# A change to a kernel

A Trainium2 kernel in raw Bass. Each change is traced through the code before it is run; then its result is given, and at the end why.

## The inputs

The reference program's inputs, by name, type and shape:

~~~text
x: float32 [2, 512, 512]
ctx_1024: float32 [2, 8192, 512]
mask_SxS2_bk0: bool [512, 8192]
L0_xattn_Wq: float32 [512, 512]
L0_xattn_bq: float32 [512]
L0_xattn_Wk: float32 [512, 512]
L0_xattn_bk: float32 [512]
L0_xattn_Wv: float32 [512, 512]
L0_xattn_bv: float32 [512]
L0_attn_W_dq: float32 [512, 128]
L0_attn_W_uq: float32 [128, 512]
L0_attn_W_dkv: float32 [512, 128]
L0_attn_W_uk: float32 [128, 512]
L0_attn_W_uv: float32 [128, 512]
L0_attn_W_o: float32 [512, 512]
L0_ffn_sim_matrix: float32 [512, 16]
L0_ffn_gates: float32 [16]
L0_ffn_q_proj: float32 [16, 512, 128]
L0_ffn_k_proj: float32 [16, 512, 128]
L0_ffn_v_proj: float32 [16, 512, 128]
L0_ffn_o_proj: float32 [16, 128, 512]
~~~

## The kernel

This version passes the check below. Parts that the changes do not touch are left out, as marked.

~~~python
from contextlib import ExitStack
import concourse.bass as bass
from concourse import mybir
F32 = mybir.dt.float32
F32R = mybir.dt.float32r
I32 = mybir.dt.int32
U8 = mybir.dt.uint8
ALU = mybir.AluOpType
ACT = mybir.ActivationFunctionType
AX = mybir.AxisListType
P = 128
B, S, D = 2, 512, 512
KEYS = 8192
NT = B * S // P
QT = S // P
DC = D // P
# ... lines 17 to 19 left out
NH, DK = 16, 32
DCQ = 128
E, H = 16, 128
EPS = 1e-5
BIG = 1e30
LOWEST = -3e38
# ... lines 26 to 29 left out
    def sb(self, name, shape, dt=F32):
        return self.ctx.enter_context(self.nc.sbuf_tensor(name, shape, dt))
    def sem(self, name):
        return self.ctx.enter_context(self.nc.semaphore(name))
def chained(eng, sem):
    count = [0]
    def link(ins):
        count[0] += 1
        ins.then_inc(sem, 1)
        eng.wait_ge(sem, count[0])
    return link
def apart(eng, waited):
    eng.sem_inc(waited, 1)
def layernorm_stats(dve, link, x, stats, mv, varp, rows_ready=None):
# ... lines 44 to 48 left out
        ins = dve.bn_aggr(mv[:, t, :], stats[:, t, :])
    link(ins)
    return dve.tensor_scalar(varp[:], mv[:, :, 1], EPS, None, ALU.add)
def queries(nc, T, io):
    with ExitStack() as ctx:
        m = Mem(nc, ctx)
        ps, x, ident = T["ps"], T["x"], T["ident"]
        wThi, wTlo = T["ghi"], T["glo"]
        xn = T["acc"]
        mask = m.sb("mask_rows", [P, 2, KEYS], U8)
        wraw, wvraw = m.sb("wraw", [P, 2, DC, D]), m.sb("wv_raw", [P, DC, D])
        Mhi, Mlo = m.sb("M_hi", [P, DC, D], F32R), m.sb("M_lo", [P, DC, D], F32R)
        xnThi, xnTlo = m.sb("xnT_hi", [P, DC, B * S], F32R), m.sb("xnT_lo", [P, DC, B * S], F32R)
        brows, dot, colsum = m.sb("bias_rows", [P, 2, D]), m.sb("dot", [P, D]), m.sb("colsum", [P, 2 * DC])
        wgcol, bb = m.sb("g_bias", [P, DC]), m.sb("bb", [P, 1])
        chl = m.sb("wqbk_halves", [P, DC, 2], F32R)
        cpair, csum = m.sb("c_pair", [P, NT, 2]), m.sb("c_sum", [P, NT])
        stats, mv = m.sb("stats", [P, NT, 6]), m.sb("mv", [P, NT, 2])
        varp, std, rstd = (m.sb(n, [P, NT]) for n in ("varp", "std", "rstd"))
        red, act_f = m.sb("red", [P, QT, NB]), m.sb("act_f", [P, NB])
# ... lines 69 to 75 stand in the diff
        mask_in = [m.sem("mask_in0"), m.sem("mask_in1")]
        ones_set, ident_set = m.sem("ones_set"), m.sem("ident_set")
        pool_step, dve_step = m.sem("a_pool_step"), m.sem("a_dve_step")
        var_ready, std_ready, xn_ready = m.sem("var_ready"), m.sem("std_ready"), m.sem("xn_ready")
# ... lines 80 to 86 left out
        with nc.Block() as block:
            @block.sync
            def _(sp):
                sp.dma_start(wraw[:, 0], io["Wq"].rearrange("(c p) e -> p c e", p=P)).then_inc(w_in[0], 16)
                sp.dma_start(x[:], io["x"].rearrange("b (t p) d -> p (b t) d", p=P)).then_inc(x_in, 16)
                sp.dma_start(wraw[:, 1], io["Wk"].rearrange("(c p) e -> p c e", p=P)).then_inc(w_in[1], 16)
                for i, n in enumerate(("bq", "bk")):
                    sp.dma_start(brows[:, i], io[n].rearrange("(a d) -> a d", a=1).to_broadcast([P, D])).then_inc(b_in, 16)
                sp.dma_start(bv[:], io["bv"].rearrange("(a d) -> a d", a=1).to_broadcast([P, D])).then_inc(bv_in, 16)
# ... lines 96 to 106 left out
            def _(pool):
                link = chained(pool, pool_step)
                link(pool.memset(ident[:], 0.0))
                pool.affine_select(out=ident[:], in_=ident[:], compare_op=ALU.not_equal, fill=1.0, base=0,
                                   pattern=[[-1, P]], channel_multiplier=1).then_inc(ident_set, 1)
                link(pool.memset(lower[:], 0.0))
                link(pool.affine_select(out=lower[:], in_=lower[:], compare_op=ALU.is_ge, fill=1.0, base=0,
# ... lines 114 to 125 stand in the diff
                pool.wait_ge(wv_in, 16)
                link(pool.tensor_copy(T["Wvhi"][:], wvraw[:]))
                pool.tensor_tensor(T["Wvlo"][:], wvraw[:], T["Wvhi"][:].bitcast(F32), ALU.subtract).then_inc(pool_step, 1)
            @block.scalar
            def _(act):
                def weights_hi(i):
                    act.wait_ge(w_turned, i + 1)
                    act.copy(wThi[:, i // 2, (i % 2) * 512:(i % 2) * 512 + 512], ps[:, i % 2]).then_inc(w_hi, 1)
# ... lines 134 to 139 left out
                for i in range(DC):
                    act.wait_ge(m_ready, i + 1)
                    act.activation(Mhi[:, i], ps[:, 2 + i % 2], ACT.Copy, scale=XSCALE).then_inc(m_hi, 1)
                    for t in (2 * i, 2 * i + 1):
                        act.wait_ge(x_turned, t + 1)
                        act.copy(xnThi[:, :, t * P:(t + 1) * P], ps[:, t % 2].rearrange("p (c r) -> p c r", c=DC)).then_inc(x_hi, 1)
                act.wait_ge(bias_ready, 1)
                for i in range(2 * DC):
                    half, j = divmod(i, DC)
                    act.wait_ge(g_ready, i + 1)
                    act.activation(T["ghi"][:, j, half * 512:half * 512 + 512], ps[:, 5 + i % 2], ACT.Identity,
                                   bias=wgcol[:, j:j + 1], scale=1.0).then_inc(g_hi, 1)
            @block.vector
            def _(dve):
                link = chained(dve, dve_step)
                link(dve.memset(T["ones"][:], 1.0))
                def weights_lo(i):
                    dve.wait_ge(w_hi, i + 1)
                    at = slice((i % 2) * 512, (i % 2) * 512 + 512)
# ... lines 159 to 175 left out
                def dots(which):
                    for j in range(DC):
                        link(dve.tensor_tensor_reduce(out=dot[:], in0=wraw[:, 1 - which, j], in1=brows[:, which], scale=1.0,
                                                      scalar=0.0, op0=ALU.mult, op1=ALU.add,
                                                      accum_out=colsum[:, which * DC + j:which * DC + j + 1]))
# ... lines 181 to 183 left out
                for i in range(DC):
# ... lines 185 to 187 left out
                    for t in (2 * i, 2 * i + 1):
                        dve.wait_ge(x_hi, t + 1)
                        at = slice(t * P, (t + 1) * P)
# ... lines 191 to 291 left out
def cross_attention(nc, T, io):
    with ExitStack() as ctx:
        m = Mem(nc, ctx)
        ps, ident, ghi, glo, live = T["ps"], T["ident"], T["ghi"], T["glo"], T["live"]
# ... lines 296 to 303 left out
        p = m.sb("probs", [P, 2, KB])
        pThi = m.sb("probsT_hi", [P, 2, KB], F32R)
        pTlo = m.sb("probsT_lo", [P, 2, KB], F32R)
        rmax, mnew, nb, dm = (m.sb(n, [P, NT]) for n in ("rmax", "mnew", "nb", "dm"))
# ... lines 308 to 316 left out
        p_ready, corr_ready = m.sem("p_ready"), m.sem("corr_ready")
        pt_ready, pthi_ready, ptlo_ready = m.sem("pt_ready"), m.sem("pt_hi_ready"), m.sem("pt_lo_ready")
        pv_ready, acc_done, l_done = m.sem("pv_ready"), m.sem("acc_done"), m.sem("l_done")
        SCORE, PT, PV, TURN = 0, 2, 4, 6
# ... lines 321 to 335 left out
        with nc.Block() as block:
# ... lines 337 to 343 left out
                def load(r):
                    b = sp.value_load(live[0:1, bass.ds(r, 1)], min_val=0, max_val=NB - 1)
                    first = isinstance(r, int)
                    for s in range(B):
                        if not first:
                            sp.wait_ge(turned[s], r * DC + DC)
                            apart(sp, T["waited"])
                            sp.wait_ge(split[s], r * 2 + 2)
                            apart(sp, T["waited"])
                        sp.dma_start(raw[:, s], context[s, b]).then_inc(ctx_in[s], 16)
                        if s == 0:
                            if not first:
                                sp.wait_ge(bias_ready, r + 1)
                                apart(sp, T["waited"])
                            sp.dma_start(mask[:], masks[b]).then_inc(mblk_in, 16)
# ... lines 359 to 417 left out
                def value(r, u):
                    s = u // QT
                    if u % QT == 0:
                        pe.wait_ge(split[s], r * 2 + 2)
                    pe.wait_ge(ptlo_ready, r * NT + u + 1)
                    pe.wait_ge(acc_done, r * NT + u - 1)
                    n = 0
                    for k in range(KC):
                        for a, b in ((pThi, chi), (pTlo, chi), (pThi, clo)):
                            ins = pe.matmul(ps[:, PV + u % 2], a[:, u % 2, k * P:(k + 1) * P], b[:, s, k],
                                            start=n == 0, stop=n == 3 * KC - 1)
                            n += 1
                    ins.then_inc(pv_ready, 1)
# ... lines 431 to 454 left out
                def probs(r, u):
                    act.wait_ge(nb_ready, r * 2 * NT + 2 * u + 2)
                    if u == 0:
                        act.wait_ge(acc_done, r * NT)
                        act.wait_ge(l_done, r * NT)
                    act.activation(p[:, u % 2], p[:, u % 2], ACT.Exp, bias=nb[:, u:u + 1], scale=1.0,
                                   accum_out=rsum[:, u:u + 1]).then_inc(p_ready, 1)
                    act.activation(corr[:, u:u + 1], dm[:, u:u + 1], ACT.Exp).then_inc(corr_ready, 1)
# ... lines 463 to 478 left out
            def _(dve):
# ... lines 480 to 491 left out
                def row_max(r, u):
                    if u == 0:
                        dve.wait_ge(bias_ready, r + 1)
                        dve.wait_ge(corr_ready, r * NT)
                    dve.wait_ge(score_ready, r * NT + u + 1)
                    dve.wait_ge(pt_ready, r * NT + u - 1)
                    apart(dve, T["waited"])
                    dve.tensor_tensor_reduce(out=p[:, u % 2], in0=ps[:, SCORE + u % 2], in1=bias[:, u % QT],
                                             scale=1.0, scalar=LOWEST, op0=ALU.add, op1=ALU.max,
                                             accum_out=rmax[:, u:u + 1]).then_inc(score_read, 1)
                    dve.wait_ge(score_read, r * NT + u + 1)
                    dve.scalar_tensor_tensor(out=mnew[:, u:u + 1], in0=rmax[:, u:u + 1], scalar=c[:, u:u + 1],
                                             in1=m_run[:, u:u + 1], op0=ALU.add, op1=ALU.max).then_inc(m_step, 1)
                    dve.wait_ge(m_step, r * 2 * NT + 2 * u + 1)
                    dve.tensor_tensor(nb[:, u:u + 1], c[:, u:u + 1], mnew[:, u:u + 1], ALU.subtract).then_inc(nb_ready, 1)
                    dve.tensor_tensor(dm[:, u:u + 1], m_run[:, u:u + 1], mnew[:, u:u + 1],
                                      ALU.subtract).then_inc(nb_ready, 1)
                    dve.wait_ge(nb_ready, r * 2 * NT + 2 * u + 2)
                    dve.tensor_copy(m_run[:, u:u + 1], mnew[:, u:u + 1]).then_inc(m_step, 1)
                def probs_lo(r, u):
                    dve.wait_ge(pthi_ready, r * NT + u + 1)
                    dve.tensor_tensor(pTlo[:, u % 2], ps[:, PT + u % 2], pThi[:, u % 2].bitcast(F32),
                                      ALU.subtract).then_inc(ptlo_ready, 1)
                def accumulate(r, u):
                    dve.wait_ge(corr_ready, r * NT + u + 1)
                    dve.wait_ge(p_ready, r * NT + u + 1)
                    dve.scalar_tensor_tensor(out=l_run[:, u:u + 1], in0=l_run[:, u:u + 1], scalar=corr[:, u:u + 1],
                                             in1=rsum[:, u:u + 1], op0=ALU.mult, op1=ALU.add).then_inc(l_done, 1)
                    dve.wait_ge(pv_ready, r * NT + u + 1)
                    dve.scalar_tensor_tensor(out=acc[:, u], in0=acc[:, u], scalar=corr[:, u:u + 1],
                                             in1=ps[:, PV + u % 2], op0=ALU.mult, op1=ALU.add).then_inc(acc_done, 1)
# ... lines 523 to 534 left out
                for g in range(DC):
                    context_lo(1, 0, g)
                taken(dve, step)
def latents(nc, T, io):
# ... lines 539 to 545 stand in the diff
        wlo = [m.sb(f"W_{n}_lo", [P, D], F32R) for n in ("uq", "uk", "uv")]
        seen, lsum, linv, scale = (m.sb(n, [P, NT]) for n in ("seen", "lsum", "linv", "scale"))
        stats, mv = m.sb("stats2", [P, NT, 6]), m.sb("mv2", [P, NT, 2])
# ... lines 549 to 561 left out
        with nc.Block() as block:
            @block.gpsimd
            def _(pool):
                pool.wait_ge(T["weights_in"], T["weights_total"])
                for n, w in enumerate(("uq", "uk", "uv")):
                    pool.tensor_copy(whi[n][:], T[w][:]).then_inc(w_split, 1)
                    pool.wait_ge(w_split, 2 * n + 1)
                    pool.tensor_tensor(wlo[n][:], T[w][:], whi[n][:].bitcast(F32), ALU.subtract).then_inc(w_split, 1)
            @block.scalar
            def _(act):
                def acc_hi(t):
# ... lines 573 to 575 left out
                    act.copy(aThi[:, t % 2], ps[:, t % 2].rearrange("p (c r) -> p c r", c=DC)).then_inc(a_hi, 1)
# ... lines 577 to 587 left out
                for i in range(4):
                    half, which = divmod(i, 2)
# ... lines 590 to 599 left out
            def _(dve):
# ... lines 601 to 627 left out
                for i in range(4):
                    half, which = divmod(i, 2)
                    at = slice(half * 512, half * 512 + 512)
# ... lines 631 to 633 left out
                for n, (which, c, half) in enumerate(GROUPS):
                    at = slice(half * 512, half * 512 + 512)
                    dve.wait_ge(qk_hi, n + 1)
                    dve.tensor_tensor(T["qkT"][which][1][:, c, at], ps[:, n % 4], T["qkT"][which][0][:, c, at].bitcast(F32),
                                      ALU.subtract).then_inc(qk_lo, 1)
            @block.tensor
            def _(pe):
# ... lines 641 to 672 left out
                for i in range(4):
                    half, which = divmod(i, 2)
                    pe.wait_ge(x_copied, (half + 1) * QT)
                    if i >= 2:
                        pe.wait_ge(llo_ready, i - 1)
                    for d in range(DC):
                        at = slice(d * B * S + half * 512, d * B * S + half * 512 + 512)
# ... lines 680 to 684 left out
                for n, (which, c, half) in enumerate(GROUPS):
                    pe.wait_ge(llo_ready, 2 * half + which + 1)
                    if n >= 4:
                        pe.wait_ge(qk_lo, n - 3)
                    for k, (a, b) in enumerate(halves):
                        ins = pe.matmul(ps[:, n % 4], (whi, wlo)[a][which][:, c * P:(c + 1) * P],
                                        l[b][:, which, half * 512:half * 512 + 512], start=k == 0, stop=k == 2)
                    ins.then_inc(qk_ready, 1)
                    if n % 2:
                        t = n // 2
                        pe.wait_ge(llo_ready, 2 + 2 * (t // QT))
                        if t >= 2:
                            pe.wait_ge(val_copied, t - 1)
                        for k, (a, b) in enumerate(halves):
                            ins = pe.matmul(ps[:, 4 + t % 2], l[a][:, 1, t * P:(t + 1) * P], (whi, wlo)[b][2][:],
                                            start=k == 0, stop=k == 2)
# ... lines 701 to 934 stand in the diff
        m = Mem(nc, ctx)
        ps, x, ident, w, y = T["ps"], T["x"], T["ident"], T["w"], T["y"]
        oT = T["acc"][:].rearrange("p t d -> p (t d)").rearrange("p (c r) -> p c r", c=DC)
        inv, chunked = m.sb("sums_inv", [P, P]), m.sb("sums_inv_chunked", [P, DC, P])
        chunkh = [m.sb(f"sums_inv_{h}", [P, DC, P], F32R) for h in ("hi", "lo")]
        RING = 3
        oThi, oTlo = m.sb("oT_hi", [P, RING, DC, P], F32R), m.sb("oT_lo", [P, RING, DC, P], F32R)
        stats, mv = m.sb("stats3", [P, NT, 6]), m.sb("mv3", [P, NT, 2])
        varp, std, rstd = (m.sb(n, [P, NT]) for n in ("varp3", "std3", "rstd3"))
        xn = m.sb("xn3", [P, 2, D])
# ... lines 945 to 953 left out
        L, L2, key, sel1, sel2, put, on, g, ex = (m.sb(n, [P, NT, E]) for n in (
            "logits", "logits2", "key", "sel1", "sel2", "put", "on", "gated", "gate_exp"))
# ... lines 956 to 969 left out
        TURN, LOGITS, COLSQ, SPREAD, OUT = 0, 2, 3, 4, 6
# ... lines 971 to 973 left out
        def rows(a):
            return a[:].unsqueeze(2).to_broadcast([P, NT, E])
        def cols(a):
            return a[:].unsqueeze(1).to_broadcast([P, NT, E])
        with nc.Block() as block:
            @block.sync
            def _(sp):
# ... lines 981 to 994 left out
            def _(pool):
# ... lines 996 to 1170 left out
                def output(t):
                    pe.wait_ge(o_lo, t + 1)
                    if t >= 2:
                        pe.wait_ge(x_ready, t - 1)
                    o, wo, n = (oThi, oTlo), (T["Wohi"], T["Wolo"]), 0
                    for d in range(DC):
                        for a, b in halves:
                            ins = pe.matmul(ps[:, OUT + t % 2], o[a][:, t % RING, d], wo[b][:, d], start=n == 0,
                                            stop=n == 3 * DC - 1)
                            n += 1
                    ins.then_inc(out_ready, 1)
# ... lines 1182 to 1232 left out
def expert_attention(nc, T, io, out):
    SC = float(H) ** -0.5
# ... lines 1235 to 1237 left out
    with ExitStack() as ctx:
        m = Mem(nc, ctx)
        ps, x, ident, w, y = T["ps"], T["x"], T["ident"], T["w"], T["y"]
        qkT = m.sb("qkT", [P, 2, B * S])
        p, pT = m.sb("y_probs", [P, 2, S]), m.sb("y_probsT", [P, 2, S])
        rmax, nb, rsum, rinv = (m.sb("y_" + n, [P, NT]) for n in ("max", "nb", "sum", "inv"))
# ... lines 1244 to 1248 left out
        s_ready, r_ready, nb_ready, p_ready = m.sem("ys_ready"), m.sem("yr_ready"), m.sem("ynb_ready"), m.sem("yp_ready")
        pt_ready, pt_copied, pv_ready, o_ready = m.sem("ypt_ready"), m.sem("ypt_copied"), m.sem("ypv_ready"), m.sem("yo_ready")
        o_turned, o_hi, o_lo = m.sem("yo_turned"), m.sem("yo_hi"), m.sem("yo_lo")
        unit_ready, added, set_aside, aside_added = (m.sem(n) for n in ("unit_ready", "unit_added", "set_aside", "aside_added"))
        x_ready, stored = m.sem("x3_ready"), m.sem("stored")
        SCORE, TURN, PT, PV, UNIT = 0, 2, 3, 4, 5
        UNITS = [(2 * pair + i, e) for pair in range(NT // 2) for e in range(E) for i in range(2)]
# ... lines 1256 to 1267 left out
        with nc.Block() as block:
# ... lines 1269 to 1318 left out
                def unit(n):
                    t, e = UNITS[n]
                    if e == 0:
                        pe.wait_ge(o_lo, t + 1)
                        pe.wait_ge(qk_copied, 2 * B)
                    if n >= 3:
                        if by_act[n - 3]:
                            pe.wait_ge(set_aside, acts[n - 3])
                        else:
                            pe.wait_ge(added, dves[n - 3])
                    for i, (a, b) in enumerate(((ohi, T["ohi"]), (olo, T["ohi"]), (ohi, T["olo"]))):
                        ins = pe.matmul(ps[:, UNIT + n % 3], a[:, t], b[:, e], start=i == 0, stop=i == 2)
                    ins.then_inc(unit_ready, 1)
                schedule(round_, unit)
            @block.scalar
            def _(act):
# ... lines 1335 to 1357 left out
                def unit(n):
                    t, e = UNITS[n]
                    if by_act[n]:
                        act.wait_ge(unit_ready, n + 1)
                        if t >= 2 and e == 1:
                            act.wait_ge(aside_added, (t - 1) * (NA - 1))
                        act.activation(aside[:, t % 2, e // ASIDE], ps[:, UNIT + n % 3], ACT.Copy,
                                       scale=w[:, t, e:e + 1]).then_inc(set_aside, 1)
                schedule(round_, unit)
            @block.gpsimd
            def _(pool):
                def unit(n):
                    t, e = UNITS[n]
                    if by_act[n] and e >= ASIDE:
                        k, i = e // ASIDE, t % 2
                        pool.wait_ge(set_aside, acts[n])
                        if k == 1:
                            if t >= 2:
                                pool.wait_ge(x_ready, t - 1)
                            pool.tensor_tensor(aside_sum[:, i], aside[:, i, 0], aside[:, i, 1], ALU.add).then_inc(aside_added, 1)
                        else:
                            pool.wait_ge(aside_added, (t - i) * (NA - 1) + 2 * (k - 2) + i + 1)
                            pool.tensor_tensor(aside_sum[:, i], aside_sum[:, i], aside[:, i, k], ALU.add).then_inc(aside_added, 1)
                schedule(lambda i, part: None, unit)
            @block.vector
            def _(dve):
                last_add = {}
                def round_(i, part):
# ... lines 1386 to 1397 left out
                    if part == 3 and i >= 3:
                        u = i - 3
                        dve.wait_ge(o_hi, u + 1)
                        dve.tensor_tensor(olo[:, u], ps[:, TURN, 0:P], ohi[:, u].bitcast(F32), ALU.subtract).then_inc(o_lo, 1)
                def other_experts(t):
                    dve.wait_ge(added, last_add[t])
                    dve.wait_ge(aside_added, (t - t % 2) * (NA - 1) + 2 * (NA - 2) + t % 2 + 1)
                    dve.tensor_tensor(x[:, t], x[:, t], aside_sum[:, t % 2], ALU.add).then_inc(x_ready, 1)
                def unit(n):
                    t, e = UNITS[n]
                    if not by_act[n]:
                        dve.wait_ge(unit_ready, n + 1)
                        if e > 0:
                            dve.wait_ge(added, last_add[t])
                        dve.scalar_tensor_tensor(out=x[:, t], in0=ps[:, UNIT + n % 3], scalar=w[:, t, e:e + 1], in1=x[:, t],
                                                 op0=ALU.mult, op1=ALU.add).then_inc(added, 1)
                        last_add[t] = dves[n]
                    if e == 3 and t % 2 and t >= 3:
                        other_experts(t - 3)
                        other_experts(t - 2)
# ... lines 1418 to 1420 left out
def program(nc, io, out):
    with ExitStack() as ctx:
        m = Mem(nc, ctx)
        T = {"ps": ctx.enter_context(nc.psum_tensor("ps", [P, 8, 512], F32))}
        T["x"] = m.sb("x", [P, NT, D])
        T["ident"] = m.sb("ident", [P, P])
        T["ones"] = m.sb("ones", [P, P])
        T["waited"] = m.sem("waited")
        T["weights_in"], T["weights_total"] = m.sem("weights_in"), 5 * 16
        T["acc"] = m.sb("acc", [P, NT, D])
        T["Wvhi"], T["Wvlo"] = m.sb("Wv_hi", [P, DC, D], F32R), m.sb("Wv_lo", [P, DC, D], F32R)
        T["Wohi"], T["Wolo"] = T["Wvhi"], T["Wvlo"]
# ... lines 1433 to 1439 stand in the diff
            T["uq"], T["uk"], T["uv"] = (latent_weights[:, 2 + i] for i in range(3))
            with ExitStack() as front:
                m = Mem(nc, front)
                T["ghi"], T["glo"] = m.sb("g_hi", [P, DC, B * S], F32R), m.sb("g_lo", [P, DC, B * S], F32R)
                T["c"] = m.sb("c", [P, NT])
                T["live"] = m.sb("live", [P, NB + 2], I32)
# ... lines 1446 to 1455 stand in the diff
            T["xnhi"], T["xnlo"] = m.sb("xn3T_hi", [P, DC, B * S], F32R), m.sb("xn3T_lo", [P, DC, B * S], F32R)
            T["ohi"], T["olo"] = m.sb("O_hi", [P, E, D], F32R), m.sb("O_lo", [P, E, D], F32R)
            T["w"], T["y"] = m.sb("w", [P, NT, E]), T["acc"][:, :, 0:3 * H]
            experts(nc, T, io)
            expert_attention(nc, T, io, out)
_INS = {"x": "x", "ctx": "ctx_1024", "mask": "mask_SxS2_bk0", "Wq": "L0_xattn_Wq", "bq": "L0_xattn_bq",
        "Wk": "L0_xattn_Wk", "bk": "L0_xattn_bk", "Wv": "L0_xattn_Wv", "bv": "L0_xattn_bv", "dq": "L0_attn_W_dq",
        "uq": "L0_attn_W_uq", "dkv": "L0_attn_W_dkv", "uk": "L0_attn_W_uk", "uv": "L0_attn_W_uv", "Wo": "L0_attn_W_o",
# ... lines 1464 to 1481 left out
~~~

## The check

Each version is built for the chip and then run in the instruction-level simulator with its race detector on. The run must end, and the outputs must be finite and agree with the reference within bounds. A version can fail by a data race, a semaphore race, a deadlock, NaN or inf, wrong values, a read of memory that it has not written, or a refusal by the build. The simulator fills memory that was never written with NaN and refuses most reads of bytes that still belong to an earlier tile. The race detector takes semaphore waits and drains, with what follows from them, as order. Queue order serves between TensorE's matmuls and transposes, except in the row-tile case below; on another engine it does not order a compute instruction's write after an earlier compute instruction's read, whatever the distance. It also counts as data races, when nothing orders them, two engines on one PSUM bank and 32-partition quadrant, reads included; two matmuls from different row tiles of one tiling mode into one bank and quadrant; and two Pool instructions in which different Q7 cores both read or both write the same 16 partitions, the cores being counted from each operand's start partition. A wait on an engine's compute instruction covers its earlier compute instructions. Most reads of SBUF or PSUM bytes last written under another tensor's name are refused, padding included.

## Change 1, to the kernel above

~~~diff
--- before.py
+++ after.py
@@ -69,7 +69,6 @@
         lower, grid = m.sb("lower", [P, NB, NB]), m.sb("grid", [P, NB, NB])
         iota_i, iota, rank, number = m.sb("iota_i", [P, NB], I32), m.sb("iota", [P, NB]), m.sb("rank", [P, NB]), m.sb("number", [P, NB])
         order, total = m.sb("order", [P, NB]), m.sb("total", [P, 1])
-        closed = m.sb("closed_raw", [P, 2, P])
         bv, bv_in = m.sb("bv_rows", [P, D]), m.sem("bv_in")
         x_in, b_in, wv_in = m.sem("x_in"), m.sem("b_in"), m.sem("wv_in")
         w_in = [m.sem("wq_in"), m.sem("wk_in")]
@@ -114,12 +113,6 @@
                                         pattern=[[-1, NB], [1, NB]], channel_multiplier=0))
                 link(pool.iota(iota_i[:], pattern=[[1, NB]], base=0, channel_multiplier=0))
                 pool.tensor_copy(iota[:], iota_i[:]).then_inc(ones_set, 1)
-                link(pool.memset(closed[:], 0.0))
-                for i, sign in enumerate((1, -1)):
-                    link(pool.affine_select(out=closed[:, i], in_=closed[:, i], compare_op=ALU.is_ge, fill=-BIG, base=0,
-                                            pattern=[[sign, P]], channel_multiplier=-sign))
-                link(pool.tensor_copy(T["closed"][:], closed[:]))
-                link(pool.tensor_copy(T["ident_r"][:], ident[:]))
                 pool.wait_ge(xn_ready, NT)
                 pool.wait_ge(bv_in, 16)
                 link(pool.tensor_tensor(x[:], x[:], bv[:].unsqueeze(1).to_broadcast([P, NT, D]), ALU.add))
@@ -539,7 +532,7 @@
     with ExitStack() as ctx:
         m = Mem(nc, ctx)
         ps, x, ident, acc = T["ps"], T["x"], T["ident"], T["acc"]
-        xn, xnT = T["o"], T["v"]
+        xn, xnT = m.sb("xn2", [P, NT, D]), T["v"]
         aThi, aTlo = m.sb("accT_hi", [P, 2, DC, P], F32R), m.sb("accT_lo", [P, 2, DC, P], F32R)
         lhi, llo = m.sb("lat_hi", [P, 2, B * S], F32R), m.sb("lat_lo", [P, 2, B * S], F32R)
         whi = [m.sb(f"W_{n}_hi", [P, D], F32R) for n in ("uq", "uk", "uv")]
@@ -701,234 +694,240 @@
                         ins.then_inc(val_ready, 1)
 def heads(nc, T, io):
     HC = P // DK
-    STEPS = NH // HC
     SC = float(DK) ** -0.5
     AHEAD = 2
     UNITS = [(b, g) for b in range(B) for g in range(3)]
-    TILES = ((0,), (1,), (2, 3))
+    PARTS = (((0, 0, 0),), ((1, 512, 0),), ((3, 896, 0), (2, 1024, P)))
+    SPAN = ((0, 512), (512, 384), (896, 384))
+    COLUMN = {kt: at for part in PARTS for kt, at, _ in part}
     NU = len(UNITS)
+    RING = 3
+    PAIRS = NH // 2
     LOADS = 6 * 16
     with ExitStack() as ctx:
         m = Mem(nc, ctx)
         ps, ident = T["ps"], T["ident"]
         q3 = [m.sb(f"q3_{j}", [3 * DK + 2, B * S], F32R) for j in range(HC)]
         k3 = [m.sb(f"k3_{j}", [3 * DK + 2, B * S], F32R) for j in range(HC)]
-        closed_r, ident_r = T["closed"], T["ident_r"]
-        pT = [[m.sb(f"head_probsT{b}{g}", [P, (512, 384, 384)[g]]) for g in range(3)] for b in range(B)]
+        pT = [m.sb(f"head_probsT{i}", [P, B, 1280])[:] for i in range(RING - 1)]
+        pT.append(T["latent"][:].rearrange("p a d -> p (a d)").rearrange("p (b n) -> p b n", b=B))
         rmax = m.sb("head_max", [P, 2, NT])
+        tri, closed_r, ident_r = m.sb("tri", [P, S]), m.sb("closed", [P, P], F32R), m.sb("ident_twice", [P, 2, P], F32R)
         mrow = [[m.sb(f"max_row_{h}{j}", [NT, P], F32R) for h in ("hi", "lo")] for j in range(2)]
-        vh = m.sb("head_v", [P, 2, NT, DK + 1])
+        hb = m.sb("head_sum_rows", [P, 2, S])
         wraw, same = T["Wo"], m.sb("same", [P, HC * NT])
         oT = T["acc"][:].rearrange("p t d -> p (t d)").rearrange("p (c r) -> p c r", c=DC)
-        sums_of = T["o"][:].rearrange("p t d -> p (t d)").rearrange("p (c r) -> p c r", c=DC)
-        pool_step, const_set, wo_in = m.sem("d_pool_step"), m.sem("head_consts"), m.sem("wo_in")
+        pool_step, tri_set, wo_in, wo_split = m.sem("d_pool_step"), m.sem("tri_set"), m.sem("wo_in"), m.sem("wo_split")
         ones_set, sums_in = m.sem("k_ones_set"), m.sem("sums_in")
         qk_in = [m.sem(f"qk_in{j}") for j in range(HC)]
         max_in = [m.sem(f"max_in{j}") for j in range(HC)]
-        row_ready, row_read, max_turned, max_split = (m.sem(n) for n in ("row_ready", "row_read", "max_turned", "max_split"))
-        unit_ready, p_ready, v_set = m.sem("unit_ready"), m.sem("hp_ready"), m.sem("head_v_set")
-        pv_ready, o_copied, l_read = m.sem("hpv_ready"), m.sem("ho_copied"), m.sem("hl_read")
+        row_ready, row_read, max_turned = m.sem("row_ready"), m.sem("row_read"), m.sem("max_turned")
+        max_hi, max_lo = m.sem("max_hi"), m.sem("max_lo")
+        unit_ready, p_ready = m.sem("unit_ready"), m.sem("hp_ready")
+        pv_ready, o_copied, l_copied = m.sem("hpv_ready"), m.sem("ho_copied"), m.sem("hl_copied")
         ROW, UNIT, TURN, PV = 0, 2, 5, 6
-        def chunk(r, k):
-            return bass.ds(r + (k // HC - 1), 1)
-        def steps(eng, body):
-            with eng.Fori(1, STEPS) as r:
-                body(r, 2 * HC)
-            body(STEPS, HC)
         with nc.Block() as block:
             @block.sync
             def _(sp):
                 order = ((0, 0, 1), (0, 1, 0))
-                def load(r, k):
-                    j = k % HC
-                    sp.wait_ge(unit_ready, r * (HC * NU) + (k - HC + 1) * NU)
-                    apart(sp, T["waited"])
+                def load(h):
+                    c, j = divmod(h, HC)
+                    if h >= HC:
+                        sp.wait_ge(unit_ready, (h - HC + 1) * NU)
                     for which in range(2):
                         for i in range(3):
-                            src = T["qkT"][which][order[which][i]][j * DK:(j + 1) * DK, chunk(r, k)]
+                            src = T["qkT"][which][order[which][i]][j * DK:(j + 1) * DK, c]
                             sp.dma_start((q3, k3)[which][j][i * DK:(i + 1) * DK].bitcast(F32),
-                                         src.rearrange("p a b -> p (a b)").bitcast(F32)).then_inc(qk_in[j], 16)
-                def max_rows(r, k):
-                    j = k % HC
-                    sp.wait_ge(max_split, r * (2 * HC) + 2 * (k + 1))
-                    apart(sp, T["waited"])
-                    for h in range(2):
-                        sp.dma_start(q3[j][3 * DK + h:3 * DK + h + 1].bitcast(F32), mrow[k % 2][h][:].bitcast(F32)).then_inc(max_in[j], 16)
-                for k in range(AHEAD + 1):
-                    load(1, k)
+                                         src.bitcast(F32)).then_inc(qk_in[j], 16)
+                def max_rows(h):
+                    j = h % HC
+                    sp.wait_ge(max_lo, h + 1)
+                    for i in range(2):
+                        sp.dma_start(q3[j][3 * DK + i:3 * DK + i + 1].bitcast(F32),
+                                     mrow[h % 2][i][:].bitcast(F32)).then_inc(max_in[j], 16)
+                load(0)
                 sp.dma_start(wraw[:], io["Wo"].rearrange("(c p) e -> p c e", p=P)).then_inc(wo_in, 16)
-                for k in range(AHEAD):
-                    max_rows(1, k)
-                def body(r, last):
-                    for k in range(HC):
-                        if k + AHEAD + 1 < last:
-                            load(r, k + AHEAD + 1)
-                        if k + AHEAD < last:
-                            max_rows(r, k + AHEAD)
-                steps(sp, body)
-                for c in range(STEPS):
-                    for k in range(HC):
-                        sp.wait_ge(l_read, (c + 1) * (B * HC) + (k + 1) * B)
-                        at = c * HC * NT + k * NT
-                        sp.dma_start(T["sums"][at:at + NT], sums_of[k * DK:k * DK + 1, c]).then_inc(sums_in, 16)
-                sp.wait_ge(sums_in, 16 * NH)
+                load(1)
+                load(2)
+                max_rows(0)
+                for k in range(NH):
+                    if k + 1 < NH:
+                        max_rows(k + 1)
+                    if k + AHEAD + 1 < NH:
+                        load(k + AHEAD + 1)
             @block.gpsimd
             def _(pool):
                 link = chained(pool, pool_step)
-                pool.sem_inc(v_set, HC)
-                pool.memset(vh[:, :, :, DK:DK + 1], 1.0).then_inc(const_set, 1)
-                def value(r, k):
-                    pool.wait_ge(pv_ready, r * (HC * NU) + (k - 1) * NU)
-                    apart(pool, T["waited"])
-                    at = r * P + (k * DK - P)
-                    pool.tensor_copy(vh[:, k % 2, :, 0:DK], T["v"][:, :, bass.ds(at, DK)]).then_inc(v_set, 1)
-                for k in range(AHEAD):
-                    value(1, k)
-                pool.wait_ge(v_set, HC + AHEAD)
+                link(pool.memset(tri[:], 0.0))
+                pool.affine_select(out=tri[:, S - P:S], in_=tri[:, S - P:S], compare_op=ALU.is_ge, fill=-BIG, base=0,
+                                   pattern=[[-1, P]], channel_multiplier=1).then_inc(tri_set, 1)
+                pool.wait_ge(tri_set, 1)
+                pool.tensor_copy(closed_r[:], tri[:, S - P:S]).then_inc(tri_set, 1)
+                pool.tensor_copy(ident_r[:], ident[:].unsqueeze(1).to_broadcast([P, 2, P])).then_inc(tri_set, 1)
                 pool.wait_ge(wo_in, 16)
                 link(pool.tensor_copy(T["Wohi"][:], wraw[:]))
-                link(pool.tensor_tensor(T["Wolo"][:], wraw[:], T["Wohi"][:].bitcast(F32), ALU.subtract))
+                pool.tensor_tensor(T["Wolo"][:], wraw[:], T["Wohi"][:].bitcast(F32), ALU.subtract).then_inc(wo_split, 1)
                 link(pool.tensor_copy(same[:], ident[:, 0:HC * NT]))
-                for c in range(1, STEPS):
+                for c in range(1, NH // HC):
                     link(pool.tensor_tensor(same[:], same[:], ident[:, c * HC * NT:(c + 1) * HC * NT], ALU.add))
                 link(pool.tensor_copy(T["place"][:].rearrange("p t (k e) -> p t k e", e=DK),
                                       same[:].rearrange("p (k t) -> p t k", t=NT).unsqueeze(3).to_broadcast([P, NT, HC, DK])))
-                def body(r, last):
-                    for k in range(HC):
-                        if k + AHEAD < last:
-                            value(r, k + AHEAD)
-                steps(pool, body)
+                def sums(pair, b):
+                    s = pair * B + b
+                    pool.wait_ge(l_copied, s + 1)
+                    for i in range(2):
+                        h = 2 * pair + i
+                        row = (2 - 2 * (pair % 2) + i) * DK
+                        at = h * NT + b * QT
+                        pool.dma_start(T["sums"][at:at + QT], hb[row:row + 1, s % 2]).then_inc(sums_in, 16)
+                for s in range(PAIRS * B):
+                    sums(s // B, s % B)
+                pool.wait_ge(sums_in, 16 * NH * B)
             @block.tensor
             def _(pe):
-                pe.sem_inc(row_ready, HC * NT)
-                pe.sem_inc(max_turned, HC)
-                pe.sem_inc(unit_ready, HC * NU)
-                pe.sem_inc(pv_ready, HC * NU)
-                def row(r, k, t):
-                    j, b, q = k % HC, t // QT, t % QT
+                def row(h, t):
+                    j, b, q = h % HC, t // QT, t % QT
+                    n = h * NT + t
                     if t == 0:
-                        pe.wait_ge(qk_in[j], r * LOADS + (k // HC) * LOADS)
-                    pe.wait_ge(row_read, r * (HC * NT) + (k * NT + t - 1))
-                    bank = ps[:, ROW + t % 2]
-                    pe.matmul(bank[:, 0:(q + 1) * P], q3[j][0:3 * DK, t * P:(t + 1) * P],
-                              k3[j][0:3 * DK, b * S:b * S + (q + 1) * P], start=True, stop=False)
-                    pe.matmul(bank[:, q * P:(q + 1) * P], closed_r[:, 0], ident_r[:], start=False,
-                              stop=True).then_inc(row_ready, 1)
-                def turn_max(r, k):
-                    pe.wait_ge(row_read, r * (HC * NT) + (k + 1) * NT)
-                    pe.wait_ge(max_split, r * (2 * HC) + 2 * k)
-                    pe.transpose(ps[0:NT, TURN, 0:P], rmax[:, k % 2], ident[:]).then_inc(max_turned, 1)
-                def unit(r, k, v):
-                    k, v = k + v // NU, v % NU
-                    j, (b, g) = k % HC, UNITS[v]
+                        pe.wait_ge(qk_in[j], (h // HC + 1) * LOADS)
+                    if n >= 2:
+                        pe.wait_ge(row_read, n - 1)
+                    pe.matmul(ps[:, ROW + t % 2, 0:(q + 1) * P], q3[j][0:3 * DK, t * P:(t + 1) * P],
+                              k3[j][0:3 * DK, b * S:b * S + (q + 1) * P], start=True, stop=True).then_inc(row_ready, 1)
+                def turn_max(h):
+                    pe.wait_ge(row_read, (h + 1) * NT)
+                    if h >= 1:
+                        pe.wait_ge(max_lo, h)
+                    pe.transpose(ps[0:NT, TURN, 0:P], rmax[:, h % 2], ident[:]).then_inc(max_turned, 1)
+                def unit(h, v):
+                    j, (b, g) = h % HC, UNITS[v]
                     if v == 0:
-                        pe.wait_ge(max_in[j], r * 32 + (k // HC) * 32)
-                    pe.wait_ge(p_ready, r * (HC * NU) + (k * NU + v - 2))
-                    col = 0
-                    for kt in TILES[g]:
-                        n, k0 = S - kt * P, b * S + kt * P
-                        pe.matmul(ps[:, UNIT + g, col:col + n], k3[j][:, k0:k0 + P], q3[j][:, k0:k0 + n], start=True, stop=False)
-                        ins = pe.matmul(ps[:, UNIT + g, col:col + P], closed_r[:, 1], ident_r[:], start=False, stop=True)
-                        col += n
-                    ins.then_inc(unit_ready, 1)
-                def value(r, k, v):
-                    b, g = UNITS[v]
-                    pe.wait_ge(p_ready, r * (HC * NU) + (k * NU + v + 1))
-                    if g == 0:
-                        if b == 0:
-                            pe.wait_ge(v_set, r * HC + (k + 1))
-                        pe.wait_ge(o_copied, r * (B * HC) + (k - 1) * B + b + 1)
-                        pe.wait_ge(l_read, r * (B * HC) + (k - 1) * B + b + 1)
-                    col = 0
-                    for kt in TILES[g]:
-                        n = S - kt * P
-                        ins = pe.matmul(ps[0:DK + 1, PV + b, kt * P:S], vh[:, k % 2, b * QT + kt], pT[b][g][:, col:col + n],
-                                        start=kt == 0, stop=kt == QT - 1)
-                        col += n
-                    ins.then_inc(pv_ready, 1)
-                for k in range(AHEAD):
-                    for t in range(NT):
-                        row(1, k, t)
-                    turn_max(1, k)
+                        pe.wait_ge(max_in[j], (h // HC + 1) * 32)
+                    n = h * NU + v
+                    if n >= 3:
+                        pe.wait_ge(p_ready, n - 2)
+                    for kt, _, col in PARTS[g]:
+                        w, k0 = S - kt * P, b * S + kt * P
+                        pe.matmul(ps[:, UNIT + g, col:col + w], k3[j][:, k0:k0 + P], q3[j][:, k0:k0 + w],
+                                  start=col == 0, stop=False, skip_group_check=True)
+                    n = len(PARTS[g])
+                    pe.matmul(ps[:, UNIT + g, 0:n * P], closed_r[:], ident_r[:, 0:n].rearrange("p n q -> p (n q)"), start=False,
+                              stop=True, skip_group_check=True).then_inc(unit_ready, 1)
+                def value(pair, b, tiles):
+                    s = pair * B + b
+                    if 0 in tiles:
+                        pe.wait_ge(p_ready, (2 * pair + 1) * NU + (b + 1) * 3)
+                        if s >= 2:
+                            pe.wait_ge(o_copied, s - 1)
+                            pe.wait_ge(l_copied, s - 1)
+                    v0, l0 = 2 * (pair % 2), 2 - 2 * (pair % 2)
+                    for kt in tiles:
+                        w, at = S - kt * P, COLUMN[kt]
+                        for quarter, i, ones in ((v0, 0, 0), (v0 + 1, 1, 0), (l0, 0, 1), (l0 + 1, 1, 1)):
+                            h = 2 * pair + i
+                            lhsT = T["ones"][:, 0:DK] if ones else T["v"][:, b * QT + kt, h * DK:(h + 1) * DK]
+                            ins = pe.matmul(ps[quarter * DK:(quarter + 1) * DK, PV + s % 2, kt * P:S], lhsT,
+                                            pT[h % RING][:, b, at:at + w], start=kt == 0, stop=kt == QT - 1)
+                    if QT - 1 in tiles:
+                        ins.then_inc(pv_ready, 1)
+                for t in range(NT):
+                    row(0, t)
+                row(1, 0)
+                row(1, 1)
+                turn_max(0)
+                for t in range(2, NT):
+                    row(1, t)
                 pe.wait_ge(ones_set, HC)
-                pe.wait_ge(const_set, 1)
-                unit(1, 0, 0)
-                unit(1, 0, 1)
-                def body(r, last):
-                    for k in range(HC):
-                        for v in range(NU):
-                            if k < HC - 1 or v + 2 < NU or last > HC:
-                                unit(r, k, v + 2)
-                            if k + AHEAD < last:
-                                for t in ((0, 1), (2, 3), (4, 5), (6,), (7,), ())[v]:
-                                    row(r, k + AHEAD, t)
-                            value(r, k, v)
-                        if k + AHEAD < last:
-                            turn_max(r, k + AHEAD)
-                steps(pe, body)
+                pe.wait_ge(tri_set, 3)
+                for k in range(NH + 2):
+                    def rows(*ts):
+                        if k + AHEAD < NH:
+                            for t in ts:
+                                row(k + AHEAD, t)
+                    def units(*vs):
+                        if k < NH:
+                            for v in vs:
+                                unit(k, v)
+                    def values(*tiles):
+                        if k >= 2:
+                            value((k - 2) // 2, k % 2, tiles)
+                    rows(0, 1)
+                    if k + 1 < NH:
+                        turn_max(k + 1)
+                    units(0)
+                    rows(2)
+                    units(1)
+                    values(0, 1)
+                    rows(3)
+                    units(2)
+                    rows(4)
+                    units(3)
+                    values(2, 3)
+                    rows(5)
+                    units(4)
+                    rows(6, 7)
+                    units(5)
             @block.scalar
             def _(act):
-                act.sem_inc(p_ready, HC * NU)
-                act.sem_inc(o_copied, HC * B)
-                def probs(r, k, v):
-                    k, v = k + v // NU, v % NU
+                def max_high(h):
+                    act.wait_ge(max_turned, h + 1)
+                    if h >= 2:
+                        act.wait_ge(max_in[(h - 2) % HC], ((h - 2) // HC + 1) * 32)
+                    act.activation(mrow[h % 2][0][:], ps[0:NT, TURN, 0:P], ACT.Copy, scale=-1.0).then_inc(max_hi, 1)
+                def probs(h, v):
                     b, g = UNITS[v]
-                    n = sum(S - kt * P for kt in TILES[g])
-                    act.wait_ge(unit_ready, r * (HC * NU) + (k * NU + v + 1))
-                    act.wait_ge(pv_ready, r * (HC * NU) + ((k - 1) * NU + v + 1))
-                    act.activation(pT[b][g][:, 0:n], ps[:, UNIT + g, 0:n], ACT.Exp, scale=SC).then_inc(p_ready, 1)
-                def output(r, k, b):
-                    act.wait_ge(pv_ready, r * (HC * NU) + (k * NU + (b + 1) * 3))
-                    rows = slice(k * DK, (k + 1) * DK)
-                    act.copy(oT[rows, chunk(r, k), b * S:(b + 1) * S], ps[0:DK, PV + b].unsqueeze(1)).then_inc(o_copied, 1)
+                    at, n = SPAN[g]
+                    act.wait_ge(unit_ready, h * NU + v + 1)
+                    if h >= RING:
+                        act.wait_ge(pv_ready, (h - RING) // 2 * B + b + 1)
+                    if h == RING - 1:
+                        act.wait_ge(wo_split, 1)
+                    act.activation(pT[h % RING][:, b, at:at + n], ps[:, UNIT + g, 0:n], ACT.Exp, scale=SC).then_inc(p_ready, 1)
+                def output(pair, b):
+                    s = pair * B + b
+                    v0, l0 = 2 * (pair % 2) * DK, (2 - 2 * (pair % 2)) * DK
+                    act.wait_ge(pv_ready, s + 1)
+                    act.copy(oT[v0:v0 + 2 * DK, pair // 2, b * S:(b + 1) * S], ps[v0:v0 + 2 * DK, PV + s % 2]).then_inc(o_copied, 1)
+                    if s >= 2:
+                        act.wait_ge(sums_in, 32 * (s - 1))
+                    act.copy(hb[l0:l0 + 2 * DK, s % 2], ps[l0:l0 + 2 * DK, PV + s % 2]).then_inc(l_copied, 1)
                 for j in range(HC):
                     act.copy(k3[j][3 * DK:3 * DK + 2].rearrange("a (t p) -> a t p", p=P),
                              T["ones"][3 * DK:3 * DK + 2].unsqueeze(1).to_broadcast([2, NT, P])).then_inc(ones_set, 1)
-                probs(1, 0, 0)
-                probs(1, 0, 1)
-                def body(r, last):
-                    for k in range(HC):
-                        for v in range(NU):
-                            if k < HC - 1 or v + 2 < NU or last > HC:
-                                probs(r, k, v + 2)
-                            if v == 3:
-                                output(r, k, 0)
-                        output(r, k, 1)
-                steps(act, body)
+                max_high(0)
+                for k in range(NH + 2):
+                    if k + 1 < NH:
+                        max_high(k + 1)
+                    for v in range(NU if k < NH else 0):
+                        probs(k, v)
+                        if v == 4 and k >= 2:
+                            output((k - 2) // 2, k % 2)
+                    if k >= NH:
+                        output((k - 2) // 2, k % 2)
             @block.vector
             def _(dve):
-                dve.sem_inc(row_read, HC * NT)
-                dve.sem_inc(max_split, 2 * HC)
-                dve.sem_inc(l_read, HC * B)
-                def row_max(r, k, t):
+                def row_max(h, t):
                     n = (t % QT + 1) * P
-                    dve.wait_ge(row_ready, r * (HC * NT) + (k * NT + t + 1))
-                    dve.tensor_reduce(rmax[:, k % 2, t:t + 1], ps[:, ROW + t % 2, 0:n], AX.X, ALU.max).then_inc(row_read, 1)
-                def split_max(r, k):
-                    dve.wait_ge(max_turned, r * HC + (k + 1))
-                    dve.tensor_scalar(mrow[k % 2][0][:], ps[0:NT, TURN, 0:P], -1.0, None, ALU.mult).then_inc(max_split, 1)
-                    dve.wait_ge(max_split, r * (2 * HC) + 2 * k + 1)
-                    dve.scalar_tensor_tensor(out=mrow[k % 2][1][:], in0=ps[0:NT, TURN, 0:P], scalar=-1.0,
-                                             in1=mrow[k % 2][0][:].bitcast(F32), op0=ALU.mult, op1=ALU.subtract).then_inc(max_split, 1)
-                def sums(r, k, b):
-                    dve.wait_ge(pv_ready, r * (HC * NU) + (k * NU + (b + 1) * 3))
-                    dve.tensor_copy(sums_of[k * DK:k * DK + 1, chunk(r, k), b * S:(b + 1) * S],
-                                    ps[DK:DK + 1, PV + b].unsqueeze(1)).then_inc(l_read, 1)
-                for k in range(AHEAD):
-                    for t in range(NT):
-                        row_max(1, k, t)
-                    split_max(1, k)
-                def body(r, last):
-                    for k in range(HC):
-                        for t in range(NT):
-                            if k + AHEAD < last:
-                                row_max(r, k + AHEAD, t)
-                            if t == 5:
-                                sums(r, k, 0)
-                        sums(r, k, 1)
-                        if k + AHEAD < last:
-                            split_max(r, k + AHEAD)
-                steps(dve, body)
+                    if t == 0 and h >= 2:
+                        dve.wait_ge(max_turned, h - 1)
+                    dve.wait_ge(row_ready, h * NT + t + 1)
+                    dve.tensor_tensor_reduce(out=ps[:, ROW + t % 2, 0:n], in0=ps[:, ROW + t % 2, 0:n], in1=tri[:, S - n:S],
+                                             scale=1.0, scalar=LOWEST, op0=ALU.add, op1=ALU.max,
+                                             accum_out=rmax[:, h % 2, t:t + 1]).then_inc(row_read, 1)
+                def max_low(h):
+                    dve.wait_ge(max_hi, h + 1)
+                    dve.scalar_tensor_tensor(out=mrow[h % 2][1][:], in0=ps[0:NT, TURN, 0:P], scalar=-1.0,
+                                             in1=mrow[h % 2][0][:].bitcast(F32), op0=ALU.mult, op1=ALU.subtract).then_inc(max_lo, 1)
+                dve.wait_ge(tri_set, 1)
+                for t in range(NT):
+                    row_max(0, t)
+                for h in range(1, NH):
+                    row_max(h, 0)
+                    row_max(h, 1)
+                    max_low(h - 1)
+                    for t in range(2, NT):
+                        row_max(h, t)
+                max_low(NH - 1)
 def experts(nc, T, io):
     Q3 = 3 * H
     with ExitStack() as ctx:
@@ -1433,7 +1432,6 @@
         T["sums"], T["place"] = m.sb("head_sums", [P, P]), m.sb("place", [P, NT, P], F32R)
         with ExitStack() as early:
             m = Mem(nc, early)
-            T["closed"], T["ident_r"] = m.sb("closed", [P, 2, P], F32R), m.sb("ident_r", [P, P], F32R)
             T["m_run"], T["l_run"] = m.sb("m_run", [P, NT]), m.sb("l_run", [P, NT])
             latent_weights = m.sb("latent_weights", [P, 5, D])
             T["dqkv"] = latent_weights[:, 0:2].rearrange("p i (c e) -> p i c e", e=DCQ)
@@ -1446,10 +1444,10 @@
                 queries(nc, T, io)
                 cross_attention(nc, T, io)
             m = Mem(nc, early)
-            T["v"], T["o"] = m.sb("v", [P, NT, D]), m.sb("o", [P, NT, D])
+            T["v"] = m.sb("v", [P, NT, D])
             T["qkT"] = [[m.sb(f"{n}T_{h}", [P, DC, B * S], F32R) for h in ("hi", "lo")] for n in ("q", "k")]
             latents(nc, T, io)
-            T["Wo"] = latent_weights[:, 0:DC]
+            T["Wo"], T["latent"] = latent_weights[:, 0:DC], latent_weights
             heads(nc, T, io)
         with ExitStack() as late:
             m = Mem(nc, late)
~~~

### Trace

1. Hunks in order.
 - `queries`: drops `closed_raw` and its Pool instructions.
 - `latents`: `xn` becomes a local `xn2` [P, NT, D] instead of `T["o"]`.
 - `heads`: the loops are unrolled. `pT` becomes a ring of three, the third on `latent_weights`. A `tri` mask goes to DVE. UNIT banks 2-4 get a packed mask matmul. PV banks 6-7 hold four column quarters. `mrow` hi moves to ACT. Sums go through `hb` and Pool DMAs on `sums_in`.
 - `program`: drops `T["closed"]`, `T["ident_r"]` and `T["o"]`, and adds `T["latent"]`.

2. Removed names. In the printed lines, `T["o"]` served `xn` in `latents` and `sums_of` in `heads`, and both are replaced. `xn2` has the same 16 KiB as the old `o`. The removed Pool instructions used `link` with self-counted values, so `chained` renumbers itself. The `ones_set` increment stays. This closes.

3. Masks. `affine_select` keeps 0 where p - i >= 0 and otherwise puts -BIG in the last 128 columns of `tri`. In `row_max`, partition is query and column is key. `tri[:, S - n:S]` puts the triangle over the last 128 of n columns, for n = 128 up to 512. In `unit`, `closed_r.T @ I` gives out[k, q] = closed[q, k], which is -BIG for k > q. Both are right. `tri_set` is 1 after the select, and Pool waits for 1 before copying. PE waits for 3 and DVE for 1. This closes.

4. UNIT g = 2. kt = 3 writes columns 0:128 with `start=True`. The Trainium skill's PSUM page says this clears the bits of the whole bank in the written quadrants. kt = 2 then writes 128:384 without start, finds clear bits and overwrites. The mask matmul adds on 0:256, the diagonal block of each. `SPAN[2]` = (896, 384) and `COLUMN` 3 -> 896, 2 -> 1024 agree with it. The ring tile is 512 + 384 + 384 = 1280 columns.

5. PV. Does one quarter's start destroy another's sums? Quarters begin at partitions 0, 32, 64 and 96 with M = 32, so each is its own quadrant, and bits clear per bank and quadrant. kt = 0 covers 0:512 and later tiles accumulate on sub-ranges. All four use K = 128, so they share the row tile. Bank reuse: s = 2 waits `o_copied` and `l_copied` >= 1, which are both reads of s = 0. s = 15 waits for 14, meaning s = 13. No conflict.

6. Is the third ring slot on `latent_weights` safe? It has 5*512 = 2560 = 2*1280 elements. Wo lands in its first four rows. Pool reads it for `Wohi` (linked) and `Wolo` (`wo_split`). ACT first writes the slot at h = 2 after `wo_split` >= 1, so both reads are done. Values read only columns that ACT wrote. For h = 3, b = 1, ACT waits `pv_ready` >= 2 before replacing head 0. h = 4 replaces head 1 with the same pair 0, and h = 5 replaces head 2 after pair 1 (3 and 4). All are covered.

7. Deadlock trip, k = 3. PE issues `row(5,0)`, `row(5,1)`, then `turn_max(4)`, which needs `row_read` 40 and `max_lo` 4. Both come from earlier DVE work. DVE's `max_low(4)` needs ACT `max_high(4)`, at the start of ACT's k = 3, which needs that turn. `probs(3,3)` needs `pv_ready` 2. PE issues `values(2,3)` of s = 1 after `unit(3,3)`, which needs only `probs(3,0)`, whose need is `pv_ready` 1. No cycle appears. At k = 16 and 17 only values and outputs remain, s = 14 and 15. The count closes at 16.

8. Max rows. TURN bank 5: ACT reads, DVE reads after `max_hi`, and PE rewrites after `max_lo`. `mrow[h % 2]` is rewritten by ACT after `max_in[(h-2) % 4]` reaches its 32 multiple. Each j has its own semaphore with two DMAs per use, and the next use, four heads on, follows `max_lo` of a later head. Those waits admit only their own increments. `qk_in[j]` needs 6*16 = 96, and the next load of j waits on `unit_ready` behind PE's wait. It closes too.

9. `hb` and `sums_in`. Pool: `pool.wait_ge(l_copied, s + 1)` and then two `pool.dma_start(...).then_inc(sums_in, 16)`. ACT: `if s >= 2: act.wait_ge(sums_in, 32 * (s - 1))`. For s = 2 the wait is 32, meant for the two DMAs of s = 0. Can DMAs of s = 1 already be adding? Their only gate is `l_copied` >= 2, raised by ACT's own s = 1 copy, which ACT issues before `output` of s = 2. So four DMAs, worth 64, may be in flight on one semaphore when ACT waits for 32. Nothing on Pool waits for the s = 0 pair before issuing the s = 1 pair.

10. Does queue order separate them? The Trainium skill's DMA page says completion is not FIFO and that two in-flight DMAs sharing a semaphore can let a wait pass early, because the later one's engine completions fill the count. So 32 can be made of one s = 0 DMA and one s = 1 DMA, or of partial counts. For s = 8 the wait is 224, while s = 7's pair can bring the total to 256. The same shape recurs from s = 2 to s = 15.

11. Is it harmless in bytes? s = 0 uses partitions 64-127 of slot 0, and s = 2 (pair 1) uses 0-63. The real reuse is s against s - 4, so stale bytes are less likely. That does not order the semaphore: the wait is still met by different increments, the thing the check counts. The final Pool wait, 16*16*2 = 512, equals 8*2*2*16 and is sound.

12. Remaining: `T["sums"][at:at + QT]` with at = 8h + 4b reaches 128 at h = 15, b = 1. Quarter `l0 + i` holds the ones sum of head 2*pair + i. Values come out right.

13. Weighing. Masks, PSUM groups, ring and progress all hold. What remains is ACT's intermediate wait on `sums_in`, with two pairs of Pool DMAs unordered in completion. It is met first at s = 2, and the structure permits it on any schedule. The forecast is a semaphore race.

Verdict before the run: it fails with a semaphore race (chance of passing: 15 in 100).

### Result

The version failed with a semaphore race.

~~~text
SemaphoreRace: Activation (I-3712) waits for semaphore $182 sums_in >= 32, which can be met by Pool (I-2604) (incremented it to 16), Pool (I-2605) (incremented it to 32) and also by Pool (I-2607) (incremented it to 48), Pool (I-2608) (incremented it to 64): on hardware the wait may pass after either.
~~~

## Trying a fix

Step 9 found it: I-2604 and I-2605 are the s = 0 pair that ACT's `sums_in >= 32` means, I-2607 and I-2608 the s = 1 pair. One semaphore per `hb` slot keeps both pairs in flight but counts them apart.

~~~diff
--- before.py
+++ after.py
@@ -719,5 +719,5 @@
         oT = T["acc"][:].rearrange("p t d -> p (t d)").rearrange("p (c r) -> p c r", c=DC)
         pool_step, tri_set, wo_in, wo_split = m.sem("d_pool_step"), m.sem("tri_set"), m.sem("wo_in"), m.sem("wo_split")
-        ones_set, sums_in = m.sem("k_ones_set"), m.sem("sums_in")
+        ones_set, sums_in = m.sem("k_ones_set"), [m.sem(f"sums_in{i}") for i in range(2)]
         qk_in = [m.sem(f"qk_in{j}") for j in range(HC)]
         max_in = [m.sem(f"max_in{j}") for j in range(HC)]
@@ -780,8 +780,9 @@
                         row = (2 - 2 * (pair % 2) + i) * DK
                         at = h * NT + b * QT
-                        pool.dma_start(T["sums"][at:at + QT], hb[row:row + 1, s % 2]).then_inc(sums_in, 16)
+                        pool.dma_start(T["sums"][at:at + QT], hb[row:row + 1, s % 2]).then_inc(sums_in[s % 2], 16)
                 for s in range(PAIRS * B):
                     sums(s // B, s % B)
-                pool.wait_ge(sums_in, 16 * NH * B)
+                for i in range(2):
+                    pool.wait_ge(sums_in[i], 16 * NH)
             @block.tensor
             def _(pe):
@@ -890,5 +891,5 @@
                     act.copy(oT[v0:v0 + 2 * DK, pair // 2, b * S:(b + 1) * S], ps[v0:v0 + 2 * DK, PV + s % 2]).then_inc(o_copied, 1)
                     if s >= 2:
-                        act.wait_ge(sums_in, 32 * (s - 1))
+                        act.wait_ge(sums_in[s % 2], 32 * (s // 2))
                     act.copy(hb[l0:l0 + 2 * DK, s % 2], ps[l0:l0 + 2 * DK, PV + s % 2]).then_inc(l_copied, 1)
                 for j in range(HC):
~~~

At s = 2 and s = 3 ACT waits for 32 on its own slot's semaphore, and at s = 14 and 15 for 224. The next pair on that semaphore needs `l_copied` from the copy behind the wait, so it is ordered after it. Each slot ends at 8 * 32 = 256 = `16 * NH`. One semaphore is added; $182 is below 256. The chief risk is a second fault that this race hid. Chance of passing: 85 in 100.

The patched version passed the check.

The run confirms that one count per `hb` slot removes the race, with no second fault that the check finds behind it; the patched version was not run on a chip. The patch cures the fault. The pairs of s and s + 1 may still overlap, nothing that the change set out to do is given up, and the price is one semaphore. The split final wait was not tested alone.

## Why change 1 failed

By the check's rule, an increment that a wait did not count must be ordered after the wait, or after the increments that the wait counted. At ACT's wait for 32 the increments of the s = 1 pair are ordered after neither. Before the change `sums_in` had one wait, SP's final `sp.wait_ge(sums_in, 16 * NH)`, which counted every increment.

On bytes, at s = 4 ACT rewrites what the s = 0 pair reads. The unpatched wait is 96 of 128 possible, so 32 can be missing, for instance four engines lagging in all eight DMAs. A chip could then put wrong sums in `T["sums"]` (not run).

The trace in hindsight. The forecast was right, and steps 9 and 10 decided it: an intermediate count on a semaphore that two pairs may be raising.

Step 11 found the true reuse, s against s - 4, but did not count its wait: 96 of 128. The result confirms its view that disjoint bytes at s = 2 do not excuse the wait. The patched version passed with masks, banks, ring and progress unchanged, which bears out steps 3 to 8 under the check.

To carry over. When a change makes a wait on a shared counter at an intermediate value, as for a double buffer that DMAs read, compare that value with all increments that may arrive before the wait passes. An increment that the wait does not count is safe if it is ordered after the wait, or after the increments that the wait counts. Otherwise completion order decides which ones met it.
